# A change to a kernel

A Trainium2 kernel in raw Bass for eight cores. Each change is traced through the code before it is run; then its result is given, and at the end why.

## The inputs

The reference program's inputs, by name, type and shape, before any split over the cores:

~~~text
L0_attn_x: float32 [4, 4096, 1024]
L0_attn_ln1_w: float32 [1024]
L0_attn_ln1_b: float32 [1024]
L0_attn_qkv_w: float32 [3072, 1024]
L0_attn_qkv_b: float32 [3072]
L0_attn_proj_w: float32 [1024, 1024]
L0_attn_proj_b: float32 [1024]
L0_attn_ln2_w: float32 [1024]
L0_attn_ln2_b: float32 [1024]
L0_attn_fc1_w: float32 [4096, 1024]
L0_attn_fc1_b: float32 [4096]
L0_attn_fc2_w: float32 [1024, 4096]
L0_attn_fc2_b: float32 [1024]
L0_ffn_w1: float32 [8, 1024, 512]
L0_ffn_b1: float32 [8, 512]
L0_ffn_w2: float32 [8, 512, 1024]
L0_ffn_b2: float32 [8, 1024]
L0_ffn_centroids: float32 [8, 1024]
L0_ffn_w_route: float32 [8, 1024]
L0_c: float32 [4, 1024]
L0_wmod: float32 [1024, 6144]
~~~

## The kernel

This version passes the check below. Parts that the changes do not touch are left out, as marked.

~~~python
import numpy as np
import ml_dtypes
import concourse.bass as bass
import concourse.mybir as mybir
from concourse.bass_utils import run_bass_kernel_spmd
F32 = mybir.dt.float32
BF16 = mybir.dt.bfloat16
U32 = mybir.dt.uint32
AF = mybir.ActivationFunctionType
ALU = mybir.AluOpType
AX = mybir.AxisListType
ts = bass.ts
D = 1024
TOK = 128
NT_OWN = 16
NT_EXT = 18
HEADS = 16
WIN = 384
DFF = 4096
NEXP = 8
# ... lines 21 to 23 left out
CAP_A = 512
CAP_B = 192
FAR = 1e6
NT_ALL = NT_OWN + 4
ROWW = D // 2 + 9
# ... lines 29 to 35 left out
        self.base = 0
# ... lines 37 to 39 left out
class Emitter:
    def __init__(self):
        self.streams = {e: [] for e in ENGS}
    def on(self, eng, fn):
        self.streams[eng].append(fn)
    def wait(self, eng, sem, val):
        if val > 0:
            self.on(eng, lambda e, s=sem.h, v=val: e.wait_ge(s, v))
    def op(self, eng, fn, inc=None):
        if inc is None:
            self.on(eng, fn)
        else:
            sem, k = inc
            self.on(eng, lambda e, f=fn, s=sem.h, kk=k: f(e).then_inc(s, kk))
class Arena:
# ... lines 55 to 60 left out
        self.base = 0
        self.top = nbytes
        self.off = 0
    def alloc(self, name, shape, dtype):
        esz = 2 if dtype == BF16 else 4
        elems = int(np.prod(shape[1:]))
        off = (self.off + 31) & ~31
        assert off + elems * esz <= self.top, (
            f"SBUF arena overflow: {name} {elems * esz}B at {off}")
        c0 = off // esz
        self.off = off + elems * esz
        return self.views[dtype][0:shape[0], c0:c0 + elems]
    def again(self, a, dtype):
        esz = 2 if a.dtype == BF16 else 4
        to = 2 if dtype == BF16 else 4
        c0 = a.offset % a.ap[0][0]
        n = a.ap[1][1]
        return self.views[dtype][0:a.ap[0][1], c0 * esz // to:(c0 + n) * esz // to]
def build_program():
# ... lines 80 to 82 left out
    x_ext = din("x_ext", [NT_EXT * TOK, D])
# ... lines 84 to 95 left out
    fc1b_fm_in = din("fc1b_fm_in", [128, 32])
# ... lines 97 to 99 left out
    ln2_fm = din("ln2_fm", [128, 16])
    b1_fm_in = din("b1_fm_in", [128, 32])
    tri_in = din("tri_in", [128, 128], BF16)
    base_in = din("base_in", [128, 16])
    tid_in = din("tid_in", [128, 16])
# ... lines 105 to 113 left out
    s_x1 = scr("s_x1", [NT_OWN, TOK, D])
    s_s2 = scr("s_s2", [NT_OWN, TOK, D])
    s_modrow = scr("s_modrow", [1, 4 * D])
    s_w = scr("s_w", [32, TOK, 4 * D], BF16)
    s_h2 = scr("s_h2", [NT_OWN, TOK, D], BF16)
    s_xs = [scr("s_xsa", [NEXP * CAP_A, ROWW], U32),
            scr("s_xsb", [NEXP * CAP_B + 64, ROWW], U32)]
    y_out = nc.dram_tensor("y", [NT_ALL * TOK, D], F32, kind="ExternalOutput").ap()
    def sb(name, shape, dtype):
        return nc.alloc_sbuf_tensor(name, list(shape), dtype).ap()
    ones_bf = sb("ones_bf", [1, 128], BF16)
    ones32 = sb("ones32", [1, 128], F32)
    ident_bf = sb("ident_bf", [128, 128], BF16)
    ident32 = sb("ident32", [128, 128], F32)
    b2_bf = sb("b2_bf", [NEXP, D], BF16)
# ... lines 129 to 134 stand in the diff
    A = Arena(nc, nc.sbuf_base, nc.sbuf_top)
    pairs_ps = [nc.alloc_psum_tensor(f"pair{i}", [128, 1024], F32)
                for i in range(2)]
    banks = [nc.alloc_psum_tensor(f"bank{i + 4}", [128, 512], F32)
             for i in range(4)]
    def bf(i):
        if i < 4:
            return pairs_ps[i // 2].ap()[:, (i % 2) * 512:(i % 2) * 512 + 512]
        return banks[i - 4].ap()
    def bb(i):
        if i < 4:
            return pairs_ps[i // 2].bitcast(BF16).ap()[
                :, (i % 2) * 1024:(i % 2) * 1024 + 1024]
        return banks[i - 4].bitcast(BF16).ap()
    E = Emitter()
    sem_stack = []
    def _alloc_sem(name):
        cm = nc.semaphore(name)
        h = cm.__enter__()
        sem_stack.append(cm)
        return Sem(h)
    BAR = _alloc_sem("BAR")
# ... lines 157 to 163 left out
    def barrier():
        for eng in ENGS:
            E.op(eng, lambda e: e.drain(), inc=BAR.bump())
        tgt = BAR.n
        for eng in ENGS:
            E.wait(eng, BAR, tgt)
    ES = {e: _alloc_sem(f"ev_{e}") for e in ("tensor", "vector", "scalar",
                                             "gpsimd")}
    had = {}
    def need(eng, *toks):
        for tk in toks:
            if tk is None or had.get((eng, id(tk[0])), 0) >= tk[1]:
                continue
            had[(eng, id(tk[0]))] = tk[1]
            E.wait(eng, tk[0], tk[1])
    def run(eng, fn, *toks):
        need(eng, *toks)
        E.op(eng, fn, inc=ES[eng].bump())
        return (ES[eng], ES[eng].n)
# ... lines 183 to 185 left out
    def move(eng, dst, src, sem, *toks):
        need(eng, *toks)
        E.op(eng, lambda e: e.dma_start(dst, src), inc=sem.bump(16))
        return (sem, sem.n)
    def mms(out, pairs, *toks):
        n = len(pairs)
        for i, (l, r) in enumerate(pairs):
            fn = (lambda e, l=l, r=r, i=i: e.matmul(
                out, l, r, start=(i == 0), stop=(i == n - 1)))
            if i < n - 1:
                quiet("tensor", fn, *(toks if i == 0 else ()))
        return run("tensor", fn, *(toks if n == 1 else ()))
    def transposes(dst, src, n, *toks):
        for c in range(n):
            fn = (lambda e, c=c: e.transpose(
                dst[:, ts(c, 128)], src[:, ts(c, 128)], ident_bf[:, :]))
            if c < n - 1:
                quiet("tensor", fn, *(toks if c == 0 else ()))
        return run("tensor", fn, *(toks if n == 1 else ()))
    def ln_stats(X, st, *toks):
        run("vector", lambda e: e.bn_stats(st[:, 0:6], X[:, 0:512]), *toks)
        t = run("vector", lambda e: e.bn_stats(st[:, 6:12], X[:, 512:1024]))
        return run("vector", lambda e: e.bn_aggr(st[:, 12:14], st[:, 0:12]), t)
    def ln_rstd(st, out, *toks):
        t = run("gpsimd", lambda e: e.tensor_scalar(
            st[:, 15:16], st[:, 13:14], EPS, None, ALU.add), *toks)
        return run("gpsimd", lambda e: e.tensor_tensor(
            out, st[:, 15:16], nhalf[:, :], ALU.pow), t, T_nhalf)
    def v3(a, n):
        return a.rearrange("p (c w) -> p c w", c=n)
# ... lines 216 to 218 left out
    A.off = A.base
    wqkv_bf = A.alloc("wqkv_bf", [128, 8 * 3072], BF16)
    wproj_bf = A.alloc("wproj_bf", [128, 8 * D], BF16)
    off_k = A.off
    kT = A.alloc("kT", [128, 8 * 12 * 128], BF16)
    vR = A.alloc("vR", [128, 8 * D], BF16)
    off_k2 = A.off
    A.off = off_k
    wmod_a = A.alloc("wmod_a", [128, 8 * 2048], BF16)
    A.off = off_k2
# ... lines 229 to 235 left out
    A.off = off_h
# ... lines 237 to 239 left out
    A.off = off_p
# ... lines 241 to 269 left out
    cb3 = v3(cbc, 8)
# ... lines 271 to 277 left out
    T_cast = {}
    def narrow(i, sem):
        q = i % 16 // 2
        if i < 16:
            src = (wfc2_s[:, ts(q, 4), :] if i % 2 else
                   wfc1_s[:, :, ts(q, 512)])
        else:
# ... lines 285 to 291 stand in the diff
    T_c = move("sync", cfm[:, :], c_fm[:, :], dsem["c"])
    T_ln1 = move("sync", lnfm[:, :], ln1_fm[:, :], dsem["ln1"])
    T_qkbin = move("sync", qkb[:, :], qkvb_fm[:, :], dsem["qkb"])
    move("sync", ident_bf[:, :], ident_bf_in[:, :], dsem["id"])
    T_id = move("sync", ident32[:, :], ident32_in[:, :], dsem["id"])
    T_xl, T_a, T_hst, T_hrdy, T_tr = {}, {}, {}, {}, {}
    def load_x(e):
        T_xl[e] = move("sync", xr[e % 3][:, :], x_ext[ts(e, 128), :],
                       dsem[f"x{e % 3}"], T_a.get(e - 3), T_hst.get(e - 3))
    for e_ in range(3):
        load_x(e_)
# ... lines 303 to 308 stand in the diff
    COL = {"Q": 0, "K": 1024, "V": 2048}
    T_w = {}
    for nm in ("K", "V", "Q"):
        T_w[nm] = move("gpsimd", wq3[:, :, COL[nm]:COL[nm] + 1024],
                       wqkv_s[:, :, COL[nm]:COL[nm] + 1024], dsem["w" + nm])
    T_wp = move("gpsimd", wp3, wproj_s, dsem["wP"])
    T_pb = move("gpsimd", projb_bf[0:1, :], projb_row[0:1, :], dsem["pb"])
    T_mk = move("gpsimd", mask_bf[0:1, :], maskrow[0:1, :], dsem["mk"])
    T_b2 = move("gpsimd", b2_bf[:, :], b2_in[:, :], dsem["b2"])
# ... lines 318 to 320 left out
    for k in range(8):
        T_cbc = run("vector", lambda e, k=k: e.tensor_copy(
            cb3[:, k, :], bass.AP(cfm.tensor, cfm.offset + k,
# ... lines 324 to 361 left out
    def ln_parts(e):
# ... lines 363 to 365 left out
        def p1():
            t["st"] = ln_stats(x, sx, T_xl[e])
        def p2():
            t["r"] = ln_rstd(sx, sx[:, 14:15], t["st"])
            t["c"] = run("vector", lambda en: en.scalar_tensor_tensor(
                x[:, :], x[:, :], sx[:, 12:13], rs(1), ALU.subtract, ALU.mult),
                t["st"], T_sc)
        def p3():
            T_hrdy[e] = run("vector", lambda en: en.scalar_tensor_tensor(
                x[:, :], x[:, :], sx[:, 14:15], rs(0), ALU.mult, ALU.add),
                t["c"], t["r"])
        def p4():
            if 1 <= e <= 16:
                T_hst[e] = move("sync", s_h[e - 1, :, :], x[:, :],
                                dsem[f"sh{e % 3}"], T_hrdy[e])
            t["st2"] = ln_stats(x, sh, T_hrdy[e])
            t["r2"] = ln_rstd(sh, sh[:, 14:15], t["st2"])
# ... lines 383 to 389 left out
    FB = (6, 7)
    fcnt = [0]
    fdone = [None, None]
    def ln_unit(e):
        i = fcnt[0] % 2
        fcnt[0] += 1
        T_tr[e] = transposes(bb(FB[i]), abf[e % 2], 8, T_a[e], fdone[i], T_id)
        def evac():
            g = e // 4
            fdone[i] = T_aT[e] = run("scalar", lambda en: en.activation(
                aT3[g % 2][:, :, ts(e % 4, 128)], v3(bb(FB[i]), 8), AF.Copy),
                T_tr[e])
        return evac
    T_aT, T_K, T_Q, T_V = {}, {}, {}, {}
    def qk_unit(g, kind, m):
# ... lines 405 to 413 left out
        tk = mms(bf(FB[i])[:, 0:n],
                 [(wq3[:, k, c:c + 128], aT3[g % 2][:, k, lo * 128:hi * 128])
                  for k in range(8)], fdone[i], T_ws[kind],
                 *[T_aT[t0 + j] for j in range(lo, hi)])
        def evac():
            ring, dst = (8, qT3) if kind == "Q" else (12, kT3)
            p0 = ((t0 + lo) % ring) * 128
            fdone[i] = run("scalar", lambda en: en.activation(
                dst[:, m, p0:p0 + n], bf(FB[i])[:, 0:n], AF.Identity,
                bias=qkb[:, c // 128:c // 128 + 1],
                scale=QSCALE if kind == "Q" else 1.0), tk, T_wb[kind])
            (T_Q if kind == "Q" else T_K)[(g, m)] = fdone[i]
        return evac
    def v_unit(e, n):
# ... lines 428 to 430 left out
        tk = mms(bf(FB[i])[:, :],
                 [(aT3[g % 2][:, k, ts(e % 4, 128)],
                   wq3[:, k, 2048 + n * 512:2048 + n * 512 + 512])
                  for k in range(8)], fdone[i], T_ws["V"], T_aT[e])
        def evac():
            fdone[i] = T_V[(e, n)] = run("scalar", lambda en: en.activation(
                vR3[:, e % 8, ts(n, 512)], bf(FB[i])[:, :], AF.Copy), tk)
# ... lines 438 to 444 left out
    T_S, T_mx, T_ex, T_T, T_cp, T_pv, T_oe, T_ot = {}, {}, {}, {}, {}, {}, {}, {}
    T_h2l, T_x1, T_x1st, T_pj, T_aoT, T_rr = {}, {}, {}, {}, {}, {}
    NP = NT_OWN * 8
    def pr(p):
        return 1 + p // 8, p % 8
    def s_pair(p):
        e, pl = pr(p)
        toks = [T_ex.get(p - 2), T_Q[(e // 4, pl)]]
# ... lines 453 to 503 left out
    def pv_pair(p):
        e, pl = pr(p)
        toks = [T_cp[p]] + [T_V[(e - 1 + j, pl // 4)] for j in range(3)]
# ... lines 507 to 530 left out
    def ao_unit(e):
# ... lines 532 to 534 left out
        def evac():
            fdone[i] = T_aoT[e] = run("scalar", lambda en: en.activation(
                aoT[e % 2][:, :], bb(FB[i])[:, :], AF.Copy),
                T_ot[e], T_pj.get(e - 2))
        return evac
    def proj_unit(e, n):
# ... lines 541 to 543 left out
        tk = mms(bf(FB[i])[:, :],
                 [(aoT[e % 2][:, ts(k, 128)], wp3[:, k, ts(n, 512)])
                  for k in range(8)]
                 + [(ones_bf[0:1, 0:128], c1_bf[0:1, ts(n, 512)])],
                 fdone[i], T_aoT[e], T_wp, T_c1)
        if n == 1:
            T_pj[e] = tk
        def evac():
            fdone[i] = T_x1[t] = run("vector", lambda en: en.tensor_tensor(
                h2[t % 2][:, ts(n, 512)], bf(FB[i])[:, :],
                h2[t % 2][:, ts(n, 512)], ALU.add), tk, T_h2l[t])
            if n == 1:
                T_x1st[t] = move("sync", s_x1[t, :, :], h2[t % 2][:, :],
                                 dsem[f"s1{t % 2}"], T_x1[t])
        return evac
    def load_h(t):
        T_h2l[t] = move("sync", h2[t % 2][:, :], s_h[t, :, :],
                        dsem[f"h{t % 2}"], T_hst[t + 1], T_x1st.get(t - 2))
# ... lines 562 to 570 left out
    for i, u in enumerate(us):
        ev = u()
# ... lines 573 to 587 left out
    tk = run("scalar", lambda e: e.activation(
        cssq[0:8, :], cent[0:8, :], AF.Square, accum_out=css[0:8, 0:1]), T_cen)
    tk = run("gpsimd", lambda e: e.tensor_scalar(
        css[0:8, 1:2], css[0:8, 0:1], 1e-24, None, ALU.max), tk)
    tk = run("gpsimd", lambda e: e.tensor_tensor(
        css[0:8, 0:1], css[0:8, 1:2], nhalf[0:8, :], ALU.pow), tk, T_nhalf)
    tk = run("vector", lambda e: e.tensor_scalar(
        cnorm_bf[0:8, :], cent[0:8, :], css[0:8, 0:1], None, ALU.mult), tk)
# ... lines 596 to 599 left out
    fdone[0] = T_rw = run("vector", lambda e: e.tensor_copy(
        rw3[:, :, 0:8], v3(bb(6)[:, 0:64], 8)), tk2)
    T_mq, T_mld, T_mrow = {}, {}, {}
    wq4 = v3(wmod_q, 8)
    def load_mod(i):
        T_mld[i] = move("gpsimd", wq4, wmod_s[:, :, 2048 + 256 * i:2304 + 256 * i],
                        dsem["wq"], T_mq.get(i - 1))
    def clamp(g, tmp, tok):
        tk = run("vector", lambda e: e.scalar_tensor_tensor(
            tmp, g, -1.0, g, ALU.mult, ALU.max), tok)
        tk = run("vector", lambda e: e.tensor_scalar(
            tmp, tmp, 0.25, None, ALU.max), tk)
        tk = run("vector", lambda e: e.tensor_scalar(
            g, g, 0.0, 2.0, ALU.is_ge, ALU.mult), tk)
        return run("vector", lambda e: e.scalar_tensor_tensor(
            g, g, -1.0, tmp, ALU.add, ALU.mult), tk)
    def mod_unit(i):
# ... lines 617 to 625 left out
        def evac():
            tk = fdone[fi] = run("scalar", lambda e: e.activation(
                g, bf(FB[fi])[0:1, 0:256], AF.Identity,
                bias=1.0 if j == 2 else 0.0), T_mq[i], T_mrow.get(i - 1))
            if j in (0, 3):
                tk = clamp(g, mrow[0:1, 256:512], tk)
            T_mrow[i] = move("sync", s_modrow[0:1, ts(i, 256)], g, dsem["mr"], tk)
# ... lines 633 to 636 left out
    def fill(i):
        if i < 6:
# ... lines 639 to 644 left out
            src = bass.AP(zr.tensor, zr.offset,
                          [[zr.ap[0][0], np_], [0, n], [1, ROWW]])
        else:
            k = i - 6
            x = y_out[(NT_OWN + 2 * k) * 128:(NT_OWN + 2 * k + 2) * 128, :]
            x = x.rearrange("(p n) (a c) -> p (n a) c", n=2, a=2)
            zr = A.again(zrow, F32)
            src = bass.AP(zr.tensor, zr.offset,
                          [[zr.ap[0][0], 128], [0, 4], [1, D // 2]])
        T_zero.append(move("scalar", x, src, dsem["z"], T_z))
        if i == 7:
# ... lines 656 to 666 stand in the diff
    for p in range(0, NP + 6):
        if p in wins:
            g, gn, left = wins[p]
            us = group_units(g)
            queue = us[0:8] + us[8:16] + us[16:]
            first_q = p + 8
            nq = 0
            if gn is not None:
                lnq = [f for e in range(4 * gn, min(4 * gn + 4, NT_EXT))
                       for f in ln_parts(e) + [lambda e=e: ln_unit(e)()]]
            lnleft = left
        if p + 1 < NP:
            s_pair(p + 1)
        if 0 <= p - 1 < NP:
            copy_pair(p - 1)
        if p >= 2 and (p - 2) % 4 == 3 and p - 2 < NP:
            o_evac(p - 2)
        if p + 1 < NP:
            softmax_pair(p + 1)
        if p % 8 == 2 and p // 8 < NT_OWN:
            load_h(p // 8)
        evs = []
        t = (p - 10) // 8
        if 0 <= t < NT_OWN:
            k = (p - 10) % 8
            if k == 0:
                evs.append(ao_unit(t + 1))
            elif k in (1, 2):
# ... lines 695 to 708 stand in the diff
            if queue:
                if len(evs) == 2:
                    for ev in evs:
                        ev()
                    evs = []
                evs.append(queue.pop(0)())
                T_qkvdone = (ES["tensor"], ES["tensor"].n)
        for ev in evs:
            ev()
        nl = -(-len(lnq) // max(1, lnleft)) if lnq else 0
        for _ in range(nl):
            lnq.pop(0)()
        left -= 1
        lnleft -= 1
        if p < NP:
            t_pair(p)
        if 0 <= p - 1 < NP:
            pv_pair(p - 1)
# ... lines 727 to 857 stand in the diff
        T_mu1[mu] = mms(bf(b)[:, 0:256],
                        [(wf1[:, m // 4 * 8 + k, ts(m % 4, 128)], zT3[g % 2][:, k, :])
                         for k in range(8)], T_ge.get(mu - 2),
                        T_zTe[2 * g], T_zTe[2 * g + 1], T_w1s[m // 4])
        T_ge[mu] = run("scalar", lambda e: e.activation(
            tT[mu % 4][:, :], bf(b)[:, 0:256], AF.Gelu,
            bias=fc1b_fm[:, m:m + 1]), T_mu1[mu], T_2.get(mu - 4),
            T_b1s[m // 4])
    def fc2(mu):
        g, m = divmod(mu, 32)
        for lt in range(2):
            for n in range(2):
                b = 4 + 2 * lt + n
                T_2[mu] = run("tensor", lambda e, lt=lt, n=n, b=b: e.matmul(
                    bf(b)[:, :], tT[mu % 4][:, ts(lt, 128)],
# ... lines 873 to 893 left out
    def out_parts(t):
        y, st, hb = x1r[t % 4], sty_[t % 2], h2b[t % 2]
        tk = {}
        def p1():
            tk["a"] = run("vector", lambda e: e.tensor_tensor(
                y[:, :], y[:, :], rs(2), ALU.mult), T_pa[(t, 1)], T_row[2])
        def p2():
            T_s2[t] = run("vector", lambda e: e.tensor_tensor(
                y[:, :], y[:, :], xres[t % 2][:, :], ALU.add), tk["a"],
                T_res[t])
            move("sync", s_s2[t, :, :], y[:, :], msem[f"s{t % 4}"], T_s2[t])
            T_s2st[t] = move("sync", y_out[ts(t, 128), :], y[:, :],
                             msem[f"s{t % 4}"], T_s2[t])
            if t + 2 < NT_OWN:
                load_res(t + 2)
        def p3():
            tk["s"] = ln_stats(y, st, T_s2[t])
            tk["r"] = ln_rstd(st, st[:, 14:15], tk["s"])
        def p4():
            T_u[t] = run("vector", lambda e: e.scalar_tensor_tensor(
                rs(3), y[:, :], st[:, 12:13], rs(0), ALU.subtract, ALU.mult),
                tk["s"], T_row[0])
        def p5():
# ... lines 917 to 920 left out
            T_h2st[t] = move("sync", s_h2[t, :, :], hb[:, :],
                             msem[f"sh{t % 2}"], T_h2[t])
# ... lines 923 to 925 left out
    def route_parts(t):
# ... lines 927 to 930 left out
        ga, tail = garg[t % 2], h2tail[t % 2]
        tk = {}
        def p1():
            T_sq[t] = run("scalar", lambda e: e.activation(
                sqj[:, :], hb[:, :], AF.Square, accum_out=rn[:, 0:1]), T_h2[t],
                T_sq.get(t - 1))
            T_h2t[t] = transposes(bb(0), hb, 8, T_h2[t], bk0[0])
        def p2():
            bk0[0] = T_h2e[t] = run("vector", lambda e: e.tensor_copy(
                h2T[:, :], bb(0)[:, :]), T_h2t[t], T_lg.get(t - 1))
            tk["x"] = run("gpsimd", lambda e: e.tensor_scalar(
                rn[:, 1:2], rn[:, 0:1], 1e-24, None, ALU.max), T_sq[t])
            tk["rn"] = run("gpsimd", lambda e: e.tensor_tensor(
                rn[:, 2:3], rn[:, 1:2], nhalf[:, :], ALU.pow), tk["x"], T_nhalf)
        def p3():
            T_lg[t] = mms(bf(1)[:, 0:16],
                          [(h2T[:, ts(k, 128)], rw_bf[:, ts(k, 16)])
                           for k in range(8)], T_h2e[t], T_posd.get(t - 1),
                          T_rw, T_b1s[7])
        def p4():
# ... lines 951 to 980 left out
        def p6():
# ... lines 982 to 992 left out
            r2 = bass.AP(r.tensor, r.offset, [[r.ap[0][0], 128], [0, 2], [1, 8]])
# ... lines 994 to 999 left out
            T_idx[t] = run("vector", lambda e: e.scalar_tensor_tensor(
                idx_all[:, ts(t, 2)], pick[:, :], -1.0, pick[:, :], ALU.mult,
                ALU.max), tk["s"])
            tk["g1"] = run("vector", lambda e: e.tensor_scalar(
                tail[:, 1:9], ga[:, 0:8], 0.5, 0.5, ALU.mult, ALU.add),
                tk["th"], *T_sc2.get(t - 2, ()))
            tk["g2"] = run("vector", lambda e: e.tensor_copy(
                tail[:, 0:1], tid[:, t:t + 1]), T_ti)
            T_sc2[t] = []
            for j in range(2):
                need("gpsimd", T_idx[t], T_h2[t], tk["g2"])
                sem = msem[f"g{2 * (t % 2) + j}"]
                E.op("gpsimd", lambda e, j=j: e.indirect_dma_start(
                    s_xs[h][:, :], bass.IndirectOffsetOnAxis(
                        ap=idx_all[:, 2 * t + j:2 * t + j + 1], axis=0),
                    h2u[t % 2][:, :], None, bounds_check=bound[h],
# ... lines 1016 to 1029 stand in the diff
        if mu >= 2:
            fc2(mu - 2)
            g, m = divmod(mu - 2, 32)
            if m == 31:
                take_out(g)
                for t in (2 * g, 2 * g + 1):
                    chores += out_parts(t)
                if g + 2 < 8:
                    for t in (2 * g + 4, 2 * g + 5):
                        chores += prep_parts(t)
                for t in (2 * g, 2 * g + 1):
                    chores += route_parts(t)
        if mu % 12 == 6 and mu // 12 < 16:
# ... lines 1043 to 1064 stand in the diff
    sel_bf = A.alloc("sel_bf", [8, 8 * 128], BF16)
    b1fm = A.alloc("b1fm", [128, 32], F32)
    gate = A.alloc("gate", [128, 16], F32)
    place = A.alloc("place", [128, 16], U32)
    nsel = A.alloc("nsel", [128, 32], F32)
    cnt = A.alloc("cnt", [128, 16], F32)
    bad = A.alloc("bad", [128, 4], F32)
    bad_bf = A.alloc("bad_bf", [128, 1], BF16)
    flag = A.alloc("flag", [1, 1], U32)
    w13 = v3(w1_bf, 64)
# ... lines 1075 to 1090 stand in the diff
        for j in range(-(-CAP[h] // 128)):
            TILES.append((i, j, e * CAP[h] + j * 128))
    first = {}
    for n, (i, j, r0) in enumerate(TILES):
        first.setdefault(i, n)
    T_xsl, T_xt, T_xe, T_f1, T_g, T_f2, T_fv, T_add, T_gate, T_place = (
# ... lines 1097 to 1109 stand in the diff
            sel_bf[0:8, ts(e_, 128)],
            bass.AP(c.tensor, c.offset, [[c.ap[0][0], 8], [0, 128]])))
    tk = run("vector", lambda e: e.reduce_sum(nsel[:, :], v3(mk_all, 32),
                                              axis=AX.X))
    T_n = run("vector", lambda e: e.tensor_reduce(
        bad[:, 0:1], nsel[:, :], AX.X, ALU.max), tk)
    for h in range(2):
        tk = run("tensor", lambda e, h=h: e.matmul(
            bf(3)[:, ts(h, 8)], onesq[:, :], macc[h][:, :], start=True,
            stop=True))
    for h in range(2):
        tk2 = run("vector", lambda e, h=h: e.tensor_scalar(
            cnt[:, ts(h, 8)], bf(3)[:, ts(h, 8)], float(CAP[h]) - 1.0, None,
            ALU.subtract), tk)
    T_cnt = tk2
    tk = run("vector", lambda e: e.tensor_reduce(
        bad[:, 1:2], cnt[:, :], AX.X, ALU.max), tk2)
    tk = run("vector", lambda e: e.tensor_reduce(
        bad[:, 2:3], bad[:, 0:2], AX.X, ALU.max), tk, T_n)
    tk = run("vector", lambda e: e.tensor_scalar(
        bad_bf[:, :], bad[:, 2:3], 1.5, None, ALU.is_ge), tk)
    tk = run("tensor", lambda e: e.matmul(
        bf(3)[0:1, 16:17], bad_bf[:, :], onesq[:, 0:1], start=True, stop=True),
        tk)
    T_flag = run("vector", lambda e: e.tensor_copy(flag[0:1, :],
                                                   bf(3)[0:1, 16:17]), tk)
    def turn(n):
        i, j, r0 = TILES[n]
# ... lines 1138 to 1154 left out
        T_f1[(i, m)] = mms(bf(2 + u % 2)[:, 0:w],
                           [(w13[:, ex * 8 + k, ts(m, 128)], xT3[:, k, 0:w])
                            for k in range(8)],
                           T_g.get(u - 2), T_e1[ex], T_flag,
                           *[T_xe[first[i] + j] for j in range(nt)])
# ... lines 1160 to 1163 left out
    def second_mm(n):
        i, j, r0 = TILES[n]
# ... lines 1166 to 1180 left out
        before = [T_add[k] for k in nxt.get(i - 1, ())]
        need("gpsimd", T_fv[n], T_place[n], *before)
        sem = esem[f"yo{n % 5}"]
        E.op("gpsimd", lambda e: e.indirect_dma_start(
            y_out[:, :], bass.IndirectOffsetOnAxis(
                ap=place[0:w, s:s + 1], axis=0),
            yo[n % 5][0:w, :], None, bounds_check=bound[2], oob_is_err=True,
            compute_op=ALU.add), inc=sem.bump(16))
        T_add[n] = (sem, sem.n)
    NI = len(ITEMS)
    nxt = {i: [n for n, x in enumerate(TILES) if x[0] == i] for i in range(NI)}
    for n in nxt[0]:
        turn(n)
    for i in range(NI):
        for m in range(4):
            first_mm(i, m)
        for n in nxt.get(i + 1, ()):
            turn(n)
        for n in nxt[i]:
# ... lines 1200 to 1206 stand in the diff
    hrow = [A.alloc(f"hrow{i}", [128, D], BF16) for i in range(2)]
    hTd = A.alloc("hTd", [128, D], BF16)
    tE = A.alloc("tE", [128, DEXP], F32)
    tEg = A.alloc("tEg", [128, DEXP], BF16)
    tTd = A.alloc("tTd", [128, DEXP], BF16)
    b1r = A.alloc("b1r", [1, NEXP * DEXP], BF16)
# ... lines 1213 to 1218 stand in the diff
    fsem = {n: _alloc_sem(f"f_{n}") for n in ("b1", "h0", "h1", "s", "o")}
    T_fb1 = move("gpsimd", b1r[0:1, :], b1_row[0:1, :], fsem["b1"])
    def over(a):
        return bass.AP(a.tensor, a.offset, [[a.ap[0][0], 128], [a.ap[1][0], 16],
                                            [0, 8]])
    va = vm_all[:, :]
    v0 = bass.AP(va.tensor, va.offset, [[va.ap[0][0], 128], [8, 16]])
    v1 = bass.AP(va.tensor, va.offset + 1, [[va.ap[0][0], 128], [8, 16]])
    l3, x3, m3 = v3(lg_all, 16), v3(gx[0], 16), v3(gx[1], 16)
    tk = run("vector", lambda e: e.tensor_tensor(x3, l3, over(v0), ALU.subtract))
    tk = run("scalar", lambda e: e.activation(gx[0][:, :], gx[0][:, :], AF.Exp),
             tk)
    tk2 = run("vector", lambda e: e.tensor_tensor(m3, l3, over(v1), ALU.is_ge))
    tk = run("vector", lambda e: e.tensor_tensor(
        gx[0][:, :], gx[0][:, :], gx[1][:, :], ALU.mult), tk, tk2)
    tk = run("vector", lambda e: e.reduce_sum(gs[:, 0:16], x3, axis=AX.X), tk)
    tk = run("vector", lambda e: e.reciprocal(gs[:, 16:32], gs[:, 0:16]), tk)
# ... lines 1236 to 1239 left out
        tk = run("tensor", lambda e, t=t: e.transpose(
            bf(0)[0:8, 0:128], gx[0][:, ts(t, 8)], ident32[:, :]), T_gd, prev)
# ... lines 1242 to 1246 left out
    for t in range(NT_OWN):
        tk = move("sync", hrow[t % 2][:, :], s_h2[t, :, :], fsem[f"h{t % 2}"],
                  f_tt.get(t - 2))
# ... lines 1250 to 1279 left out
        for nn in range(2):
            tok_y = run("vector", lambda e, nn=nn: e.tensor_tensor(
                yd[:, ts(nn, 512)], bf(4 + nn)[:, :], rs(0)[:, ts(nn, 512)],
                ALU.mult), f_o[t], f_ost.get(t - 1))
        tk = run("vector", lambda e: e.tensor_tensor(
            yd[:, :], yd[:, :], sd[:, :], ALU.add), tok_y, T_sd)
        f_ost[t] = move("sync", y_out[ts(t, 128), :], yd[:, :], fsem["o"], tk)
# ... lines 1287 to 1292 stand in the diff
            reg = e.alloc_register(f"flag_{eng}")
            e.reg_load(reg, flag[0:1, 0:1])
            with e.If_ne(reg, 0):
                for f in general[eng]:
                    f(e)
        E.on(eng, fn)
# ... lines 1299 to 1301 left out
def _stage_inputs(inputs):
    f32 = np.float32
    def spare(n, cap):
        out = np.zeros((n, 9), f32)
        out[:, 0] = NT_OWN * TOK + np.arange(n) % cap
# ... lines 1307 to 1309 left out
    shared = {
# ... lines 1311 to 1338 left out
        "base_in": np.tile(np.concatenate([
# ... lines 1340 to 1348 left out
    for core in range(8):
# ... lines 1350 to 1379 left out
    for core in range(8):
# ... lines 1381 to 1385 left out
~~~

## The check

Each version is built for the chip and then run in the instruction-level simulator with its race detector on. The run must end, and the outputs must be finite and agree with the reference within bounds. A version can fail by a data race, a semaphore race, a deadlock, NaN or inf, wrong values, a read of memory that it has not written, or a refusal by the build. The simulator fills memory that was never written with NaN and refuses most reads of bytes that still belong to an earlier tile. The race detector takes semaphore waits and drains, with what follows from them, as order. Queue order serves between TensorE's matmuls and transposes, except in the row-tile case below; on another engine it does not order a compute instruction's write after an earlier compute instruction's read, whatever the distance. It also counts as data races, when nothing orders them, two engines on one PSUM bank and 32-partition quadrant, reads included; two matmuls from different row tiles of one tiling mode into one bank and quadrant; and two Pool instructions in which different Q7 cores both read or both write the same 16 partitions, the cores being counted from each operand's start partition. A wait on an engine's compute instruction covers its earlier compute instructions. Most reads of SBUF or PSUM bytes last written under another tensor's name are refused, padding included.

## Change 1, to the kernel above

~~~diff
--- before.py
+++ after.py
@@ -129,6 +129,10 @@
     rw_bf = sb("rw_bf", [128, 128], BF16)
     repl = sb("repl", [128, 4 * D], F32)
     nhalf = sb("nhalf", [128, 1], F32)
+    lnfm2 = sb("lnfm2", [128, 16], F32)
+    lnb2_bf = sb("lnb2_bf", [128, 8], BF16)
+    fc1b_fm = sb("fc1b_fm", [128, 32], F32)
+    stz = [sb(f"stz{i}", [128, 16], F32) for i in range(4)]
     cbc = sb("cbc", [128, 8 * 128], BF16)
     def rs(i):
         return repl[:, i * D:(i + 1) * D]
@@ -285,7 +289,7 @@
             src = w2_s[q] if i % 2 else w1_s[q]
         T_cast[i] = move("gpsimd", v3(s_w[i], 4 if i % 2 else 8), src, sem)
     dsem = {n: _alloc_sem(f"d_{n}") for n in (
-        *[f"c{i}" for i in range(16)], *[f"f1{i}" for i in range(6)],
+        "ln2", "fb", *[f"c{i}" for i in range(16)], *[f"f1{i}" for i in range(6)],
         "c", "ln1", "qkb", "id", "cen", "wm0", "wm1", "wm2", "wm3", "wK", "wV", "wQ",
         "wP", "pb", "mk", "b2", "x0", "x1", "x2", "sh0", "sh1", "sh2", "h0", "h1",
         "s10", "s11", "wq", "mr", "z")}
@@ -303,6 +307,10 @@
     wr_src = bass.AP(wrouteT.tensor, 0, [[8, 128], [1024, 8], [1, 8]])
     move("sync", v3(wr_st, 8), wr_src, dsem["cen"])
     T_cen = move("sync", cent[:, :], cent_in[:, :], dsem["cen"])
+    T_ln2 = move("sync", lnfm2[:, :], ln2_fm[:, :], dsem["ln2"])
+    T_fb = move("sync", fc1b_fm[:, :], fc1b_fm_in[:, :], dsem["fb"])
+    T_lnb2 = run("vector", lambda e: e.tensor_copy(lnb2_bf[:, :], lnfm2[:, 8:16]),
+                 T_ln2)
     T_wm = [move("gpsimd", wm3[:, 2 * i:2 * i + 2, :],
                  wmod_s[:, 2 * i:2 * i + 2, 0:2048], dsem[f"wm{i}"])
             for i in range(4)]
@@ -656,11 +664,130 @@
             for h in range(2):
                 move("scalar", s_xs[h][:, D // 2:ROWW], (spare_a, spare_b)[h][:, :],
                      dsem["z"], T_zero[-1])
+    off_a = A.off
+    A.off = A.base
+    wfc1_bf = A.alloc("wfc1_bf", [128, 8 * DFF], BF16)
+    wfc2_bf = A.alloc("wfc2_bf", [128, 32 * D], BF16)
+    x1r = [A.alloc(f"x1r{i}", [128, D], F32) for i in range(4)]
+    zb = A.alloc("zb", [128, D], BF16)
+    zT = [A.alloc(f"zT{i}", [128, 8 * 256], BF16) for i in range(2)]
+    off_z = A.off
+    lg_all = A.alloc("lg_all", [128, NT_OWN * 8], F32)
+    mk_all = A.alloc("mk_all", [128, NT_OWN * 16], F32)
+    vm_all = A.alloc("vm_all", [128, NT_OWN * 8], F32)
+    idx_all = A.alloc("idx_all", [128, NT_OWN * 2], U32)
+    macc = [A.alloc(f"macc{i}", [128, 8], BF16) for i in range(2)]
+    base_c = A.alloc("base_c", [128, 16], F32)
+    onesq = A.alloc("onesq", [128, 128], BF16)
+    off_r = A.off
+    xres = [A.alloc(f"xres{i}", [128, D], F32) for i in range(2)]
+    tT = [A.alloc(f"tT{i}", [128, 256], BF16) for i in range(4)]
+    h2u = [A.alloc(f"h2u{i}", [128, ROWW], U32) for i in range(2)]
+    h2b = [A.again(h, BF16)[:, 0:D] for h in h2u]
+    h2tail = [A.again(h, F32)[:, D // 2:ROWW] for h in h2u]
+    h2T = A.alloc("h2T", [128, D], BF16)
+    sqj = A.alloc("sqj", [128, D], BF16)
+    fc2b_bf = A.alloc("fc2b_bf", [1, D], BF16)
+    tri = A.alloc("tri", [128, 128], BF16)
+    sty_ = [A.alloc(f"sty{i}", [128, 16], F32) for i in range(2)]
+    rin = [A.alloc(f"rin{i}", [128, 4], F32) for i in range(2)]
+    mskb = A.alloc("mskb", [128, 8], BF16)
+    rows = A.alloc("rows", [128, 8], F32)
+    past = A.alloc("past", [128, 8], F32)
+    prod = A.alloc("prod", [128, 16], F32)
+    pick = A.alloc("pick", [128, 2], F32)
+    tid = A.alloc("tid", [128, NT_OWN], F32)
+    garg = [A.alloc(f"garg{i}", [128, 16], F32) for i in range(2)]
+    wf1 = v3(wfc1_bf, 64)
+    wf2 = v3(wfc2_bf, 32)
+    zT3 = [v3(z, 8) for z in zT]
+    msem = {n: _alloc_sem(f"m_{n}") for n in (
+        [f"f1{i}" for i in range(8)] + [f"f2{i}" for i in range(8)]
+        + [f"c{i}" for i in range(16, 32)] + ["f2b", "tr", "bc", "ti", "r0", "r1", "r2"]
+        + [f"x{i}" for i in range(4)] + [f"r{i}x" for i in range(2)]
+        + [f"s{i}" for i in range(4)] + ["sh0", "sh1"]
+        + [f"g{i}" for i in range(4)])}
+    CAP = (CAP_A, CAP_B)
+    bound = {}
+    def set_bounds(e):
+        for h in range(2):
+            reg = e.alloc_register(f"bound{h}")
+            e.reg_mov(reg, NEXP * CAP[h] - 1)
+            bound[h] = e.snap(reg)
+        reg = e.alloc_register("bound2")
+        e.reg_mov(reg, NT_ALL * TOK - 1)
+        bound[2] = e.snap(reg)
+    E.on("gpsimd", set_bounds)
+    def wide(j):
+        return bass.AP(s_modrow.tensor, j * D, [[0, 128], [1, D]])
+    T_m1, T_res, T_s2, T_s2st, T_u, T_h2 = {}, {}, {}, {}, {}, {}
+    T_h2st, T_sc2, T_h2t, T_h2e, T_sq, T_lg = {}, {}, {}, {}, {}, {}
+    T_lgd, T_pos, T_posd, T_msk, T_idx, T_macc = {}, {}, {}, {}, {}, {}
+    def load_x1(t, *toks):
+        T_m1[t] = move("sync", x1r[t % 4][:, :], s_x1[t, :, :],
+                       msem[f"x{t % 4}"], T_s2st.get(t - 4), T_u.get(t - 4),
+                       *toks)
+    def load_res(t):
+        T_res[t] = move("sync", xres[t % 2][:, :], x_ext[ts(t + 1, 128), :],
+                        msem[f"r{t % 2}x"], T_s2.get(t - 2))
+    T_zt, T_zTe, T_zb, T_mu1, T_ge, T_2, T_2o, T_pa = {}, {}, {}, {}, {}, {}, {}, {}
+    T_w1s, T_b1s = {}, {}
+    bk0 = [None]
+    def fold(q, b=1, tok=None):
+        for m in range(4 * q, 4 * q + 4):
+            tk = mms(bf(b)[:, 64 + m:65 + m],
+                     [(wf1[:, 8 * q + k, ts(m % 4, 128)], lnb2_bf[:, k:k + 1])
+                      for k in range(8)], T_f1[q], T_lnb2, T_b1s.get(q - 1), tok)
+        T_b1s[q] = run("vector", lambda e: e.tensor_tensor(
+            fc1b_fm[:, 4 * q:4 * q + 4], bf(b)[:, 64 + 4 * q:68 + 4 * q],
+            fc1b_fm[:, 4 * q:4 * q + 4], ALU.add), tk, T_fb)
+        for k in range(8):
+            T_w1s[q] = run("vector", lambda e, k=k: e.tensor_scalar(
+                wf1[:, 8 * q + k, :], wf1[:, 8 * q + k, :],
+                lnfm2[:, k:k + 1], None, ALU.mult), tk, T_ln2)
+    def prep_parts(t, *toks):
+        x, st, g = x1r[t % 4], stz[t % 4], t // 2
+        tk = {}
+        def p1():
+            tk["s"] = ln_stats(x, st, T_m1[t])
+            tk["r"] = ln_rstd(st, st[:, 14:15], tk["s"])
+        def p2():
+            T_zb[t] = run("vector", lambda en: en.tensor_scalar(
+                zb[:, :], x[:, :], st[:, 12:13], st[:, 14:15],
+                ALU.subtract, ALU.mult), tk["r"], tk["s"], T_zt.get(t - 1),
+                *toks)
+        def p3():
+            T_zt[t] = transposes(bb(0), zb, 8, T_zb[t], bk0[0])
+        def p4():
+            bk0[0] = T_zTe[t] = run("vector", lambda en: en.tensor_copy(
+                zT3[g % 2][:, :, ts(t % 2, 128)], v3(bb(0), 8)),
+                T_zt[t], T_mu1.get((g - 1) * 32 - 1))
+        return [p1, p2, p3, p4]
+    def z_unit(t):
+        i = fcnt[0] % 2
+        fcnt[0] += 1
+        T_zt[t] = transposes(bb(FB[i]), zb, 8, T_zb[t], fdone[i])
+        def evac():
+            fdone[i] = T_zTe[t] = run("vector", lambda e: e.tensor_copy(
+                zT3[0][:, :, ts(t % 2, 128)], v3(bb(FB[i]), 8)), T_zt[t])
+        return evac
+    def fold_unit(q):
+        i = fcnt[0] % 2
+        fcnt[0] += 1
+        fold(q, FB[i], fdone[i])
+        fdone[i] = T_b1s[q]
+        return lambda: None
+    T_f1, T_f2 = {}, {}
+    A.off = off_a
+    zp = []
+    tail = {117: lambda: zp[0][0](), 118: lambda: zp[0][1](), 119: lambda: z_unit(0),
+            120: lambda: zp[1][0](), 121: lambda: zp[1][1](), 122: lambda: z_unit(1)}
+    for q in range(4):
+        tail[123 + 2 * q] = lambda q=q: fold_unit(q)
     s_pair(0)
     softmax_pair(0)
     queue = []
     lnq = []
-    T_f1 = {}
     wins = {0: (1, 2, 14), 16: (2, 3, 30), 48: (3, 4, 30), 80: (4, None, 30)}
     left = 1
     first_q = 0
@@ -695,14 +822,27 @@
                 evs.append(proj_unit(t + 1, k - 1))
         if p % 8 == 4 and p < NP:
             evs.append(mod_unit(p // 8))
-        if p % 5 == 3 and p // 5 < 16:
-            narrow(p // 5, dsem[f"c{p // 5}"])
-        if p == 113:
-            assert not queue
-            for q in range(6):
-                T_f1[q] = move("scalar", wqkv_bf[:, ts(q, 4096)], s_w[2 * q],
-                               dsem[f"f1{q}"], T_cast[2 * q], T_qkvdone)
-        if p % 8 == 6 and p // 8 < 8:
+        if p % 8 == 6 and p // 8 < 16:
+            narrow(p // 8, dsem[f"c{p // 8}"])
+        if 113 <= p < 119:
+            assert not queue and not lnq
+            q = p - 113
+            T_f1[q] = move("sync", wqkv_bf[:, ts(q, 4096)], s_w[2 * q],
+                           dsem[f"f1{q}"], T_cast[2 * q], T_qkvdone)
+        if p == 114:
+            for t in range(4):
+                load_x1(t, T_qkvdone, T_a[15], T_a[16], T_a[17], T_hst[15],
+                        T_hst[16], T_tr[16], T_tr[17])
+            zp = [prep_parts(t, T_tr[16], T_tr[17]) for t in range(2)]
+        if p in tail:
+            ev = tail[p]()
+            if ev is not None:
+                evs.append(ev)
+        if p == 128:
+            for q in range(3):
+                T_f2[q] = move("sync", kT[:, ts(q, 4096)], s_w[2 * q + 1],
+                               msem[f"f2{q}"], T_cast[2 * q + 1], T_S[NP - 1])
+        if p % 8 == 2 and p // 8 < 8:
             fill(p // 8)
         nu = -(-len(queue) // max(1, left))
         for _ in range(min(nu, 2)):
@@ -727,131 +867,26 @@
     for n in ("s10", "s11", "sh0", "sh1", "sh2", "mr", "z"):
         need("sync", (dsem[n], dsem[n].n))
     barrier()
-    A.off = A.base
-    wfc1_bf = A.alloc("wfc1_bf", [128, 8 * DFF], BF16)
-    wfc2_bf = A.alloc("wfc2_bf", [128, 32 * D], BF16)
-    lg_all = A.alloc("lg_all", [128, NT_OWN * 8], F32)
-    mk_all = A.alloc("mk_all", [128, NT_OWN * 16], F32)
-    vm_all = A.alloc("vm_all", [128, NT_OWN * 8], F32)
-    idx_all = A.alloc("idx_all", [128, NT_OWN * 2], U32)
-    macc = [A.alloc(f"macc{i}", [128, 8], BF16) for i in range(2)]
-    base_c = A.alloc("base_c", [128, 16], F32)
-    onesq = A.alloc("onesq", [128, 128], BF16)
-    off_r = A.off
-    x1r = [A.alloc(f"x1r{i}", [128, D], F32) for i in range(4)]
-    xres = [A.alloc(f"xres{i}", [128, D], F32) for i in range(2)]
-    zb = A.alloc("zb", [128, D], BF16)
-    zT = [A.alloc(f"zT{i}", [128, 8 * 256], BF16) for i in range(2)]
-    tT = [A.alloc(f"tT{i}", [128, 256], BF16) for i in range(4)]
-    h2u = [A.alloc(f"h2u{i}", [128, ROWW], U32) for i in range(2)]
-    h2b = [A.again(h, BF16)[:, 0:D] for h in h2u]
-    h2tail = [A.again(h, F32)[:, D // 2:ROWW] for h in h2u]
-    h2T = A.alloc("h2T", [128, D], BF16)
-    sqj = A.alloc("sqj", [128, D], BF16)
-    fc1b_fm = A.alloc("fc1b_fm", [128, 32], F32)
-    fc2b_bf = A.alloc("fc2b_bf", [1, D], BF16)
-    lnfm2 = A.alloc("lnfm2", [128, 16], F32)
-    lnb2_bf = A.alloc("lnb2_bf", [128, 8], BF16)
-    tri = A.alloc("tri", [128, 128], BF16)
-    stz = [A.alloc(f"stz{i}", [128, 16], F32) for i in range(4)]
-    sty_ = [A.alloc(f"sty{i}", [128, 16], F32) for i in range(2)]
-    rin = [A.alloc(f"rin{i}", [128, 4], F32) for i in range(2)]
-    mskb = A.alloc("mskb", [128, 8], BF16)
-    rows = A.alloc("rows", [128, 8], F32)
-    past = A.alloc("past", [128, 8], F32)
-    prod = A.alloc("prod", [128, 16], F32)
-    pick = A.alloc("pick", [128, 2], F32)
-    tid = A.alloc("tid", [128, NT_OWN], F32)
-    garg = [A.alloc(f"garg{i}", [128, 16], F32) for i in range(2)]
-    wf1 = v3(wfc1_bf, 64)
-    wf2 = v3(wfc2_bf, 32)
-    zT3 = [v3(z, 8) for z in zT]
-    msem = {n: _alloc_sem(f"m_{n}") for n in (
-        [f"f1{i}" for i in range(8)] + [f"f2{i}" for i in range(8)]
-        + [f"c{i}" for i in range(16, 32)] + ["fb", "f2b", "ln", "tr", "bc", "ti", "r0", "r1", "r2"]
-        + [f"x{i}" for i in range(4)] + [f"r{i}x" for i in range(2)]
-        + [f"s{i}" for i in range(4)] + ["sh0", "sh1"]
-        + [f"g{i}" for i in range(4)])}
-    CAP = (CAP_A, CAP_B)
-    bound = {}
-    def set_bounds(e):
-        for h in range(2):
-            reg = e.alloc_register(f"bound{h}")
-            e.reg_mov(reg, NEXP * CAP[h] - 1)
-            bound[h] = e.snap(reg)
-        reg = e.alloc_register("bound2")
-        e.reg_mov(reg, NT_ALL * TOK - 1)
-        bound[2] = e.snap(reg)
-    E.on("gpsimd", set_bounds)
-    def wide(j):
-        return bass.AP(s_modrow.tensor, j * D, [[0, 128], [1, D]])
-    T_m1, T_res, T_s2, T_s2st, T_u, T_h2 = {}, {}, {}, {}, {}, {}
-    T_h2st, T_sc2, T_h2t, T_h2e, T_sq, T_lg = {}, {}, {}, {}, {}, {}
-    T_lgd, T_pos, T_posd, T_msk, T_idx, T_macc = {}, {}, {}, {}, {}, {}
-    def load_x1(t):
-        T_m1[t] = move("sync", x1r[t % 4][:, :], s_x1[t, :, :],
-                       msem[f"x{t % 4}"], T_s2st.get(t - 4), T_u.get(t - 4))
-    def load_res(t):
-        T_res[t] = move("sync", xres[t % 2][:, :], x_ext[ts(t + 1, 128), :],
-                        msem[f"r{t % 2}x"], T_s2.get(t - 2))
-    load_x1(0)
-    load_x1(1)
-    T_ln2 = move("sync", lnfm2[:, :], ln2_fm[:, :], msem["ln"])
-    T_fb = move("sync", fc1b_fm[:, :], fc1b_fm_in[:, :], msem["fb"])
-    for t in (2, 3):
-        load_x1(t)
-    T_row = [move("sync", rs(i), wide(j), msem[f"r{i}"])
-             for i, j in ((0, 2), (1, 1), (2, 0))]
+    for q in range(8):
+        if q not in T_f2:
+            T_f2[q] = move("sync", wfc2_bf[:, ts(q, 4096)], s_w[2 * q + 1],
+                           msem[f"f2{q}"], T_cast[2 * q + 1])
+        if q == 3:
+            T_row = [move("sync", rs(i), wide(j), msem[f"r{i}"])
+                     for i, j in ((0, 2), (1, 1), (2, 0))]
+            T_tri = move("sync", tri[:, :], tri_in[:, :], msem["tr"])
+            T_ti = move("sync", tid[:, :], tid_in[:, :], msem["ti"])
+            T_bc = move("sync", base_c[:, :], base_in[:, :], msem["bc"])
+        if q in (3, 4):
+            T_f1[q + 3] = move("sync", wfc1_bf[:, ts(q + 3, 4096)],
+                               s_w[2 * q + 6], msem[f"f1{q + 3}"],
+                               T_cast[2 * q + 6])
     for t in (0, 1):
         load_res(t)
-    T_tri = move("sync", tri[:, :], tri_in[:, :], msem["tr"])
-    T_ti = move("sync", tid[:, :], tid_in[:, :], msem["ti"])
-    T_bc = move("sync", base_c[:, :], base_in[:, :], msem["bc"])
-    T_f2 = {}
-    for q in range(8):
-        if q not in T_f1:
-            T_f1[q] = move("scalar", wfc1_bf[:, ts(q, 4096)], s_w[2 * q],
-                           msem[f"f1{q}"], T_cast[2 * q])
-        T_f2[q] = move("scalar", wfc2_bf[:, ts(q, 4096)], s_w[2 * q + 1],
-                       msem[f"f2{q}"], T_cast[2 * q + 1])
     T_f2b = move("gpsimd", fc2b_bf[0:1, :], fc2b_row[0:1, :], msem["f2b"])
     T_onesq = run("vector", lambda e: e.memset(onesq[:, :], 1.0))
     for i in range(2):
         T_macc[i] = run("vector", lambda e, i=i: e.memset(macc[i][:, :], 0.0))
-    T_lnb2 = run("vector", lambda e: e.tensor_copy(lnb2_bf[:, :], lnfm2[:, 8:16]),
-                 T_ln2)
-    T_zt, T_zTe, T_zb, T_mu1, T_ge, T_2, T_2o, T_pa = {}, {}, {}, {}, {}, {}, {}, {}
-    T_w1s, T_b1s = {}, {}
-    bk0 = [None]
-    def fold(q):
-        for m in range(4 * q, 4 * q + 4):
-            tk = mms(bf(1)[:, 64 + m:65 + m],
-                     [(wf1[:, 8 * q + k, ts(m % 4, 128)], lnb2_bf[:, k:k + 1])
-                      for k in range(8)], T_f1[q], T_lnb2, T_b1s.get(q - 1))
-        T_b1s[q] = run("vector", lambda e: e.tensor_tensor(
-            fc1b_fm[:, 4 * q:4 * q + 4], bf(1)[:, 64 + 4 * q:68 + 4 * q],
-            fc1b_fm[:, 4 * q:4 * q + 4], ALU.add), tk, T_fb)
-        for k in range(8):
-            T_w1s[q] = run("vector", lambda e, k=k: e.tensor_scalar(
-                wf1[:, 8 * q + k, :], wf1[:, 8 * q + k, :],
-                lnfm2[:, k:k + 1], None, ALU.mult), tk, T_ln2)
-    def prep_parts(t):
-        x, st, g = x1r[t % 4], stz[t % 4], t // 2
-        tk = {}
-        def p1():
-            tk["s"] = ln_stats(x, st, T_m1[t])
-            tk["r"] = ln_rstd(st, st[:, 14:15], tk["s"])
-        def p2():
-            T_zb[t] = run("vector", lambda en: en.tensor_scalar(
-                zb[:, :], x[:, :], st[:, 12:13], st[:, 14:15],
-                ALU.subtract, ALU.mult), tk["r"], tk["s"], T_zt.get(t - 1))
-        def p3():
-            T_zt[t] = transposes(bb(0), zb, 8, T_zb[t], bk0[0])
-        def p4():
-            bk0[0] = T_zTe[t] = run("vector", lambda en: en.tensor_copy(
-                zT3[g % 2][:, :, ts(t % 2, 128)], v3(bb(0), 8)),
-                T_zt[t], T_mu1.get((g - 1) * 32 - 1))
-        return [p1, p2, p3, p4]
     def fc1(mu):
         g, m = divmod(mu, 32)
         b = 2 + mu % 2
@@ -1016,14 +1051,9 @@
                     oob_is_err=False), inc=sem.bump(16))
                 T_sc2[t].append((sem, sem.n))
         return [p1, p2, p3, p4, p5, p6]
-    for t in range(2):
-        for f in prep_parts(t):
-            f()
     chores = [f for t in (2, 3) for f in prep_parts(t)]
     for mu in range(256 + 2):
-        if mu == 0:
-            fold(0)
-        if mu % 4 == 1 and mu // 4 < 7:
+        if mu % 4 == 1 and mu // 4 < 7 and mu // 4 + 1 not in T_w1s:
             fold(mu // 4 + 1)
         if mu < 256:
             fc1(mu)
@@ -1043,22 +1073,38 @@
             narrow(16 + mu // 12, msem[f"c{16 + mu // 12}"])
         if chores and mu % 32 >= 2:
             chores.pop(0)()
-    for f in chores:
+    esem = {n: _alloc_sem(f"e_{n}") for n in (
+        [f"w1{i}" for i in range(8)] + [f"w2{i}" for i in range(8)]
+        + ["b1", "gb"] + [f"xs{i}" for i in range(8)]
+        + [f"yo{i}" for i in range(5)])}
+    T_e1, T_e2 = {}, {}
+    def load_expert(i):
+        T_e1[i] = move("sync", wfc1_bf[:, ts(i, 4096)], s_w[16 + 2 * i],
+                       esem[f"w1{i}"], T_cast[16 + 2 * i], T_mu1[255])
+        T_e2[i] = move("sync", wfc2_bf[:, ts(i, 4096)], s_w[17 + 2 * i],
+                       esem[f"w2{i}"], T_cast[17 + 2 * i], T_2o[NT_OWN - 1])
+    load_expert(0)
+    load_expert(1)
+    for i, f in enumerate(chores):
+        if i == 10:
+            for e_ in range(2, NEXP):
+                load_expert(e_)
         f()
     for n in ["sh0", "sh1"] + [f"s{i}" for i in range(4)]:
-        need("sync", (msem[n], msem[n].n))
+        need("gpsimd", (msem[n], msem[n].n))
     for n in [f"g{i}" for i in range(4)]:
         need("gpsimd", (msem[n], msem[n].n))
     barrier()
     A.off = A.base
     w1_bf = A.alloc("w1_bf", [128, NEXP * 8 * DEXP], BF16)
     w2_bf = A.alloc("w2_bf", [128, NEXP * 4 * D], BF16)
-    A.off = off_r
     off_e = A.off
     xsu = [A.alloc(f"xs{i}", [128, ROWW], U32) for i in range(8)]
     xs = [A.again(x, BF16)[:, 0:D] for x in xsu]
     xtail = [A.again(x, F32)[:, D // 2:ROWW] for x in xsu]
     xT = A.alloc("xT", [128, 8 * 512], BF16)
+    assert A.off <= off_z
+    A.off = off_r
     hT = A.alloc("hT", [128, 4 * 512], BF16)
     yo = [A.alloc(f"yo{i}", [128, D], F32) for i in range(5)]
     off_f = A.off
@@ -1075,16 +1121,6 @@
     w23 = v3(w2_bf, 32)
     xT3 = v3(xT, 8)
     hT3 = v3(hT, 4)
-    esem = {n: _alloc_sem(f"e_{n}") for n in (
-        [f"w1{i}" for i in range(8)] + [f"w2{i}" for i in range(8)]
-        + ["b1", "gb"] + [f"xs{i}" for i in range(8)]
-        + [f"yo{i}" for i in range(5)])}
-    T_e1, T_e2 = {}, {}
-    for e_ in range(NEXP):
-        T_e1[e_] = move("scalar", w1_bf[:, ts(e_, 4096)], s_w[16 + 2 * e_],
-                        esem[f"w1{e_}"], T_cast[16 + 2 * e_])
-        T_e2[e_] = move("scalar", w2_bf[:, ts(e_, 4096)], s_w[17 + 2 * e_],
-                        esem[f"w2{e_}"], T_cast[17 + 2 * e_])
     ITEMS = [(h, e) for h in range(2) for e in range(NEXP)]
     TILES = []
     for i, (h, e) in enumerate(ITEMS):
@@ -1097,13 +1133,13 @@
         {}, {}, {}, {}, {}, {}, {}, {}, {}, {})
     def load_xs(n):
         i, j, r0 = TILES[n]
-        T_xsl[n] = move("sync", xsu[n % 8][:, :], s_xs[ITEMS[i][0]][r0:r0 + 128, :],
+        T_xsl[n] = move("scalar", xsu[n % 8][:, :], s_xs[ITEMS[i][0]][r0:r0 + 128, :],
                         esem[f"xs{n % 8}"], T_xt.get(n - 8), T_gate.get(n - 8),
                         T_place.get(n - 8))
     for n in range(8):
         load_xs(n)
-    T_b1 = move("sync", b1fm[:, :], b1_fm_in[:, :], esem["b1"])
-    T_gb = move("sync", rs(0), wide(3), esem["gb"])
+    T_b1 = move("gpsimd", b1fm[:, :], b1_fm_in[:, :], esem["b1"])
+    T_gb = move("gpsimd", rs(0), wide(3), esem["gb"])
     for e_ in range(NEXP):
         c = ident_bf[0:8, e_:e_ + 1]
         T_sel = run("vector", lambda e, e_=e_, c=c: e.tensor_copy(
@@ -1200,7 +1236,7 @@
             second_mm(n)
     for i in range(5):
         need("gpsimd", (esem[f"yo{i}"], esem[f"yo{i}"].n))
-    usual = E.streams
+    usual, known = E.streams, dict(had)
     E.streams = {e: [] for e in ENGS}
     barrier()
     A.off = off_e
@@ -1213,6 +1249,8 @@
     gx = [A.alloc(f"gx{i}", [128, 8 * NT_OWN], F32) for i in range(2)]
     gs = A.alloc("gs", [128, 2 * NT_OWN], F32)
     gTb = A.alloc("gTb", [8, NT_OWN * TOK], BF16)
+    assert A.off <= off_z
+    A.off = off_r
     yd = A.alloc("yd", [128, D], F32)
     sd = A.alloc("sd", [128, D], F32)
     assert A.off <= off_f
@@ -1287,6 +1325,8 @@
     need("sync", f_ost[NT_OWN - 1])
     general = E.streams
     E.streams = usual
+    had.clear()
+    had.update(known)
     def last_part(eng):
         need(eng, T_flag)
         def fn(e):
~~~

### Trace

1. Inventory, in diff order.
- `lnfm2`, `lnb2_bf`, `fc1b_fm` and `stz` leave the arena and become fixed tensors.
- `dsem` gains "ln2" and "fb"; their loads and `T_lnb2` move to the start.
- A large block (the second phase's layout, `msem`, `set_bounds`, `fold`, `prep_parts`) moves before the attention loop. `z_unit`, `fold_unit` and `tail` are new.
- In the loop, `narrow` runs at p%8==6 and `fill` at p%8==2. T_f1 loads run on sync at p=113..118, `load_x1` at 114, the tail at 117..129, and three fc2 pieces into `kT` at 128.
- After the barrier the remaining weights load on sync. The fold loop skips pieces already done.
- Expert weight loads move before the second barrier. The final store waits move to gpsimd.
- `xs` and `xT` move under off_z. `load_xs` goes to scalar, b1 and gb to gpsimd. `had` is saved and restored.

2. Do the aliased weight addresses agree? wqkv_bf is 8*3072*2 = 49152 B at 0, and wproj_bf 16384 B ends at 65536. kT is 24576 B, 65536..90112. wfc1_bf is 0..65536 and wfc2_bf 65536..131072. T_f1 q=0..5 fills 6*8192 = 49152 B, exactly wqkv. T_f2 q=0..2 fills 24576 B, exactly kT. vR starts at 90112 and is untouched before the barrier, as is wproj. After the barrier q=3 gives `T_f1[6]` from `s_w[12]` and q=4 gives `T_f1[7]` from `s_w[14]`, both matching 2*q. Every piece is loaded once.

3. Are readers of the old bytes finished? T_f1 waits T_qkvdone, the tensor token after the last queue unit, and `assert not queue and not lnq` guards it. T_f2 waits `T_S[NP - 1]`; `s_pair(127)` is issued at p=126, so the token exists at 128. The body that sets T_S is left out; its name and its use as a token suggest the score matmul.

4. Are the cast sources ready? narrow(i) is issued at p=8i+6. T_f1[5] at p=118 needs T_cast[10], from p=86. T_f2[2] at 128 needs T_cast[5], from p=46. narrow(15) is at 126, before the loads after the barrier. Each consumer names its T_cast. fill(7) comes at p=58, still before the final "z" wait.

5. `load_x1` at p=114 reads `s_x1[0..3]` from DRAM but names no T_x1st. Is that read after write unordered? In iteration 114, `load_h(14)` is emitted earlier on sync and waits T_x1st[12], the seventh store on s10: value 112. `load_h(13)` had waited T_x1st[11] on s11. Store 14 is not yet issued, so the count cannot be met by a later one. Sync has therefore seen the full counts for tiles 0..3. Ordered.

6. What lay under x1r (131072..147456), zb (to 149504) and zT (to 157696)? The phase-one allocations after vR are left out. The named waits T_a[15..17], T_hst[15], T_hst[16], T_tr[16], T_tr[17] and T_qkvdone match the last users of the three `xr` slots, `abf` and `aT`. Tile 17 is not stored to s_h, so no T_hst[17] is missing. Whether zrow or another buffer lies there cannot be seen. zb's vector write follows T_m1, hence all of these waits; zT's follows T_zt, which follows zb.

7. Do the extra units break the two-bank ring FB = (6, 7)? A third unit before the evacuations would use a stale fdone. p=119: z only. 122: ao + z, two. 123: proj + fold, two. 124: proj + mod, no tail entry. 125, 127, 129: fold only. Never three. `fold_unit` passes fdone[i] before replacing it with T_b1s[q], so the next matmul in that bank waits for the vector read.

8. fold arithmetic: q=0 writes columns 64..67, each a complete start/stop group; the Trainium skill's PSUM page says first_mm clears bits and not data, so earlier columns survive. Vector reads them after tk. The in-place scaling of wf1 also waits tk. q=3 at p=129 follows T_b1s[2]. In phase two, mu=1, 5, 9 are skipped, mu=13 runs fold(4) in bank 1, and mu=25 runs fold(7); fc1 at mu=16 uses piece 4. No piece is scaled twice.

9. prep chain: zp[0][0] at 117 makes the statistics after T_m1[0], 118 writes zb, 119 transposes. zp[1][1] at 121 takes T_zt[0], which now exists. prep_parts(2) later finds T_zt[1]. Neither uses `rs`, so loading T_row after the barrier is soon enough. The `t` clobbered at p=114 is not used again in the printed rest of that iteration.

10. Expert loads before the barrier: fc1 bytes wait T_mu1[255] and fc2 bytes T_2o[15]. T_2o's assignment is left out; the existing dictionary fits the last output matmul per tile. Does i==10 occur? At mu=257 chores gain 2*5 out parts and 2*6 route parts, and the previous 22 were drained by 30 pops over mu=226..255. So 22 remain and experts 2..7 are loaded. Their casts end at mu=186. No sync wait names a token emitted later, so no cycle forms.

11. Final waits on gpsimd: the s and sh stores are complete before gpsimd's BAR increment, so all engines see them, including the accumulating DMA into y_out and the general branch's reads of s_s2 and s_h2. The DMA page demands exactly that for accumulates. The scatters' g waits stay on gpsimd.

12. Space: xs is 8 slots of 2084 B at a 2112 B stride, from 131072 to 147940; aligned 147968, plus xT 8192 = 156160 ≤ 157696. General branch: 18432 B through b1r, then 1024 + 128 + 4096, giving 154752 ≤ 157696. yd and sd take 8192 from off_r, under hT plus five yo. lg_all and vm_all lie above off_z and survive. Fixed tensors grow by under 0.5 KiB. Semaphores: about 150 of the 256 on the core, of which some are reserved.

13. load_xs on scalar: its waits name tokens already emitted, so the queue cannot block itself, and s_xs is complete behind the barrier. T_gb overwrites rs(0) after the last vector read, by the barrier. Restoring `had` from `known` only brings back waits that the conditional branch had masked, so it adds order.

14. Weighing: no printed line fails. The riskiest access is the early x1r load over phase-one buffers and from s_x1. The DRAM side is closed by `load_h`'s `T_x1st.get(t - 2)`, the SBUF side by the token list at p=114, subject to the unseen layout. The forecast is a pass, with a data race on an unseen neighbour as the main alternative.

Verdict before the run: it passes the check (chance of passing: 77 in 100).

### Result

The version passed the check. It also gave the right result on a Trainium2 chip.

## Why change 1 passed

A near version failed with a data race:

~~~text
RaceCondition: Single-core race (core 0)
WRITE(arena_43) without proper synchronization with prior op READ(arena_43) which is SP_sequencer instruction #399, but this WRITE is only synchronized with SP_sequencer instructions through #397.
Prior Instruction I-437 :  SP TensorLoad out=[R[SP_flag_sync]] in=[dt.uint32@arena_43_set+46848:[[47512, 1], [1, 1]]] 
Current Instruction I-16036 : DVE TensorCopy out=[dt.uint32@arena_43_set+46848:[[47512, 1], [1, 1]]] in=[dt.float32@pair1_set+528:[[1024, 1], [1, 1]]]  update:S[ev_vector]++1
~~~

From that version to this one:

~~~diff
--- before.py
+++ after.py
@@ -1237,5 +1237,5 @@
     for i in range(5):
         need("gpsimd", (esem[f"yo{i}"], esem[f"yo{i}"].n))
-    usual = E.streams
+    usual, known = E.streams, dict(had)
     E.streams = {e: [] for e in ENGS}
     barrier()
@@ -1326,4 +1326,6 @@
     general = E.streams
     E.streams = usual
+    had.clear()
+    had.update(known)
     def last_part(eng):
         need(eng, T_flag)
~~~

The weak place is `last_part`. Each engine's usual stream must hold a real wait that covers T_flag before `e.reg_load(reg, flag[0:1, 0:1])`, from its `need(eng, T_flag)` or from earlier in that stream. `need` drops a wait when `had` already holds an equal or higher value. The general branch is emitted earlier in Python, and its `move("sync", y_out[ts(t, 128), :], yd[:, :], fsem["o"], tk)` records sync as having seen a vector token later than T_flag. That wait sits in `general`, which runs only after the flag has been read. `known` with `had.clear()` and `had.update(known)` removes these entries, so the wait on T_flag is emitted.

The near version lacks exactly these lines. Its message names both sides: the SP load into `R[SP_flag_sync]`, and the DVE copy from `pair1_set+528`. The latter is column 512 + 16 of the pair, hence `bf(3)[0:1,16:17]`, the source of the T_flag copy. SP could read the flag before it was written.

The earlier kernel had the same polluted `had`. There `load_xs` ran on sync and named T_xt, T_gate and T_place of earlier tiles. Turns come after T_flag, so those waits likely carried the order. Their calls and token engines are left out. This change moves `load_xs` to scalar. The rule comes from the code and the message.

The trace in hindsight. Step 13 decided it: "Restoring `had` from `known` only brings back waits that the conditional branch had masked" is true. It never names T_flag or the flag read, though, and step 14 ranks the x1r load as riskiest instead. The recount agrees for 49152, 112 for the seventh s10 store, 22 chores against 30 pops, 156160, 154752 and 149 semaphores for "about 150". Steps 3 and 10 guessed what T_S and T_2o stand for, and step 6 left the phase-one layout unseen. The pass settles these for the simulator's check, and the chip run gave right values.

To carry over. When a wait-eliding cache is shared with code emitted into a conditional stream, check that its entries are restored before unconditional code relies on them. Check this especially when a change moves to another queue the waits that may have hidden the gap.
